# A change to a kernel

A Trainium2 kernel in raw Bass. Each change is traced through the code before it is run; then its result is given, and at the end why.

## The inputs

From the reference program:

~~~python
kernel_name = 'mk_adj_preln_d2_adj_r2_6b5831'
~~~

The reference program's inputs, by name, type and shape:

~~~text
x: float32 [128, 128, 256]
adj: int32 [128, 128, 128]
L0_gnn_W: float32 [256, 256]
L0_gnn_a: float32 [512, 1]
L1_gnn_attn_w: float32 [3, 512]
L1_gnn_attn_b: float32 [3]
L1_gnn_W1: float32 [3, 256, 1024]
L1_gnn_b1: float32 [3, 1024]
L1_gnn_W2: float32 [3, 1024, 256]
L1_gnn_b2: float32 [3, 256]
L1_gnn_g1: float32 [3, 256]
L1_gnn_beta1: float32 [3, 256]
L1_gnn_g2: float32 [3, 256]
L1_gnn_beta2: float32 [3, 256]
~~~

## The kernel

This version passes the check below. Parts that the changes do not touch are left out, as marked.

~~~python
from contextlib import ExitStack
import concourse.bass as bass
from concourse import mybir
F32 = mybir.dt.float32
F32R = mybir.dt.float32r
BF16 = mybir.dt.bfloat16
I32 = mybir.dt.int32
ALU = mybir.AluOpType
ACT = mybir.ActivationFunctionType
P = 128
D = 256
G = 4
B = 128
NG = B // G
L = 3
HID = 4 * D
MC = HID // P
DC = D // P
# ... lines 19 to 24 stand in the diff
    def __init__(self, i, a, b):
        self.i, self.a, self.b = i, a, b
# ... lines 27 to 35 left out
    def value(self):
        return self.i * self.a + self.b
def peeled(i, n):
    return isinstance(i, int) and i == n
def value(n):
    return n.value() if isinstance(n, At) else n
def here(k):
    return isinstance(k, At) or 0 <= k < NG
def seq(k, l):
    if isinstance(k, At):
        return k * L + ((L + 1) * l - L)
    at = L * k + (L + 1) * l
    return sum(L * kk + (L + 1) * ll < at for kk in range(NG) for ll in range(L))
# ... lines 49 to 53 left out
def some(n):
    return isinstance(n, At) or n > 0
def settle(eng, held, n):
    if isinstance(n, At):
        eng.sem_inc(held, 1)
MM2_LAG = 2
def build_program(nc, x, adj, W0, a0, attn_w, attn_b, W1, b1, W2, b2, g1, be1, g2, be2, out):
    ctx = ExitStack()
    with ctx:
        def sb(name, shape, dt=F32):
            return ctx.enter_context(nc.sbuf_tensor(name, [P] + shape, dt))
# ... lines 65 to 74 left out
        a0_row = sb("a0_row", [2, D])
        wij_row = sb("wij_row", [L, 2, D])
        b_att = sb("b_att", [L])
        g1_row = sb("g1_row", [L, D])
        bb_row = sb("bb_row", [L, D])
        g2_row = sb("g2_row", [L, D])
        be2_row = sb("be2_row", [L, D])
        g1_col = sb("g1_col", [L, DC])
# ... lines 83 to 88 stand in the diff
        ht_hi = sb("ht_hi", [2, DC, G * P], F32R)
        ht_lo = sb("ht_lo", [2, DC, G * P], F32R)
        x1 = sb("x1", [G, D])
        adj_sb = sb("adj_sb", [G, P], I32)
        mask0 = sb("mask0", [G, P], BF16)
# ... lines 94 to 100 stand in the diff
        x_lo = sb("x_lo", [G, D], F32R)
# ... lines 102 to 104 left out
        hn0 = sb("hn0", [G, D])
        h0_hi = sb("h0_hi", [DC, 2 * P], F32R)
        h0_lo = sb("h0_lo", [DC, 2 * P], F32R)
# ... lines 108 to 117 stand in the diff
                        rstd=sb(name + "_rstd", [G]), nmr=sb(name + "_nmr", [G]))
# ... lines 119 to 131 stand in the diff
        mask_park = nc.dram_tensor("mask_park", [NG, P, G * P], BF16, kind="Internal").ap()
        s = {}
        for name in (
            "const_in", "w0_in", "w1_hi_made", "w2_hi_made", "w2_split", "bb_made", "w1_biased", "b1_made",
            "const_made", "ident_zero", "w1_split", "w0_split", "hold_vector", "hold_sync",
# ... lines 137 to 147 stand in the diff
            "y_made", "yst_six", "yst_mv", "yst_ve", "yst_rstd", "yst_nmr", "y_norm", "y_scaled", "y_final",
# ... lines 149 to 153 left out
        s_mask = [sem(f"mask_in{l}") for l in range(L)]
# ... lines 155 to 177 left out
        def _(sp):
            def load_w1(l):
                sp.dma_start(w1_stage, W1[l].rearrange("(c p) n -> p c n", p=P)).then_inc(s_w1[l], 16)
            def load_w2(l):
                sp.dma_start(w2_stage, W2[l].rearrange("(c p) n -> p c n", p=P)).then_inc(s_w2[l], 16)
            sp.dma_start(x1[:], x_g[0]).then_inc(s["x_in"], 16)
            sp.dma_start(w0_stage, W0.rearrange("(c p) n -> p c n", p=P)).then_inc(s["w0_in"], 16)
            sp.dma_start(adj_sb[:], adj_g[0]).then_inc(s["adj_in"], 16)
            for t, src in ((a0_row, row(a0.rearrange("n o -> (n o)"), 2 * D)), (wij_row, row(attn_w.rearrange("l n -> (l n)"), L * 2 * D)),
# ... lines 187 to 191 left out
                sp.dma_start(dst, src).then_inc(s["const_in"], 16)
            with nc.allow_non_contiguous_dma(reason="three short columns, once"):
                sp.dma_start(g1_col[:], g1.rearrange("l (c p) -> p l c", p=P)).then_inc(s["const_in"], 16)
                sp.dma_start(be1_col[:], be1.rearrange("l (c p) -> p l c", p=P)).then_inc(s["const_in"], 16)
                sp.dma_start(b1_col[:], b1.rearrange("l (c p) -> p l c", p=P)).then_inc(s["const_in"], 16)
            sp.dma_start(b2_row, row(b2.rearrange("l n -> (l n)"), L * D)).then_inc(s["const_in"], 16)
            load_w1(0)
            load_w2(0)
            def load_layers():
                for l in range(1, L):
                    sp.wait_ge(s["w1_split"], l)
                    load_w1(l)
                    sp.wait_ge(s["w2_split"], l)
                    load_w2(l)
            def load_x(k):
                if not here(k):
                    return
                if some(k):
                    sp.wait_ge(s_x[0], value(k))
                settle(sp, s["hold_sync"], k)
                if some(k * 16):
                    sp.wait_ge(s["x1_out"], value(k * 16))
                settle(sp, s["hold_sync"], k * 16)
                sp.dma_start(x1[:], x_g[value(k)]).then_inc(s["x_in"], 16)
            def load_adj(k):
                if not here(k):
                    return
                if some(k * 2):
                    sp.wait_ge(s["mask_made"], value(k * 2))
                settle(sp, s["hold_sync"], k * 2)
                sp.dma_start(adj_sb[:], adj_g[value(k)]).then_inc(s["adj_in"], 16)
            def park_mask(k):
                if not here(k):
                    return
                sp.wait_ge(s["mask_made"], value(k * 2 + 2))
                settle(sp, s["hold_sync"], k * 2 + 2)
                sp.dma_start(mask_park[value(k)], mask_out[:].rearrange("p g m -> p (g m)")).then_inc(s["mask_parked"], 16)
            def store_x1(k):
                if not here(k):
                    return
                sp.wait_ge(s["x1_made"], value(k + 1))
                settle(sp, s["hold_sync"], k + 1)
                sp.dma_start(out_g[value(k)], x1[:]).then_inc(s["x1_out"], 16)
            def load_mask(k, l):
                if not here(k):
                    return
# ... lines 238 to 244 stand in the diff
                load_mask(i + 1, 0)
# ... lines 246 to 256 left out
            sp.wait_ge(s["out_added"], 16 * NG)
            sp.wait_ge(s["x1_out"], 16 * NG)
        @block.gpsimd
        def _(pool):
            pool.memset(ident[:], 0.0).then_inc(s["ident_zero"], 1)
            pool.wait_ge(s["ident_zero"], 1)
            pool.affine_select(out=ident[:], in_=ident[:], compare_op=ALU.not_equal, fill=1.0, base=0,
# ... lines 264 to 269 stand in the diff
                n = k if l is None else seq(k, l)
# ... lines 271 to 273 left out
            def x_low(k, l, half):
# ... lines 275 to 281 left out
                pool.tensor_tensor(x_lo[:, two], X[:, l, two], x_hi[:, two].bitcast(F32),
                                   ALU.subtract).then_inc(s["x_lo_made"], 1)
            def h_scale(k, l, half):
# ... lines 285 to 296 left out
                pool.tensor_tensor(H[:, k % 2, two], X[:, l, two], g1_row[:, l:l + 1, :].to_broadcast([P, 2, D]),
                                   ALU.mult).then_inc(s["h_scaled"], 1)
            def h_bias(k, l, half):
# ... lines 300 to 306 left out
                pool.tensor_tensor(H[:, k % 2, two], H[:, k % 2, two], bb_row[:, l:l + 1, :].to_broadcast([P, 2, D]),
                                   ALU.add).then_inc(s["h_res"], 1)
            def y_scale(k, l, half):
# ... lines 310 to 313 left out
                pool.tensor_tensor(H[:, k % 2, two], H[:, k % 2, two], g2_row[:, l:l + 1, :].to_broadcast([P, 2, D]),
                                   ALU.mult).then_inc(s["y_scaled"], 1)
            def w2_low(l):
                pool.wait_ge(s["w2_hi_made"], l + 1)
                pool.tensor_tensor(w2_lo[:, l], w2_stage, w2_hi[:, l].bitcast(F32),
                                   ALU.subtract).then_inc(s["w2_split"], 1)
            def a_low(k, l, m):
# ... lines 321 to 326 left out
                pool.tensor_tensor(a_lo[:, m % 2], A[:, m % 2], a_hi[:, m % 2].bitcast(F32),
                                   ALU.subtract).then_inc(s["a_split"], 1)
# ... lines 329 to 336 left out
            def iteration(i):
                for t in range(L):
                    ffn = pair(i, t, 0)
                    att = pair(i, t, -2)
                    mid = pair(i, t, -1)
# ... lines 342 to 413 left out
        def _(act):
# ... lines 415 to 424 left out
            def gelu(k, l, m):
# ... lines 426 to 434 left out
                act.activation(A[:, m % 2], ps_mm[m % 2][:], ACT.Gelu, bias=b1_col[:, l, m:m + 1]).then_inc(s["gelu_made"], 1)
# ... lines 436 to 457 left out
            def r_norm(k):
# ... lines 459 to 463 left out
                norm("r", "rst_", k, lambda g: X[:, 0, g], lambda g: x1[:, g], ACT.Relu, s_x[0])
            def x0_norm(k):
                if not here(k):
                    return
# ... lines 468 to 484 stand in the diff
                    return
                n = seq(k, l)
                act.wait_ge(s["p_turned"], value(n + 1))
                if some(n * 2):
                    act.wait_ge(s["agg_made"], value(n * 2))
                act.activation(pt_hi[:], ps_s[:], ACT.Copy).then_inc(s["p_hi_made"], 1)
# ... lines 491 to 498 left out
            def h0_high(k, half):
# ... lines 500 to 505 left out
                act.activation(h0_hi[:].rearrange("p c n -> p (c n)"), ps_0[:], ACT.Relu).then_inc(s["h0_hi_made"], 1)
            def wh_high(k, half):
# ... lines 508 to 512 left out
                if some(k * 2):
# ... lines 514 to 527 stand in the diff
                    return
                act.wait_ge(s["z_turned"], value(k + 1))
                if some(k * 2):
                    act.wait_ge(s["z_agg"], value(k * 2))
                act.activation(pt0_hi[:], ps_0[:], ACT.Copy).then_inc(s["z_hi_made"], 1)
            def elu_exp(k):
                if not here(k):
                    return
                act.wait_ge(s["z_out_made"], value(k * 2 + 2))
                act.activation(UE0[:].rearrange("p a g m -> p (a g m)"), hn0[:].rearrange("p g d -> p (g d)"),
                               ACT.Exp).then_inc(s["elu_exped"], 1)
            def iteration(i):
                for t in range(L):
                    ffn = pair(i, t, 0)
                    att = pair(i, t, -2)
                    mid = pair(i, t, -1)
                    post = pair(i, t, 1)
                    for m in range(MC):
                        gelu(*ffn, m)
                        if m == 0:
                            if t == 1:
# ... lines 549 to 561 stand in the diff
                            if t == 1:
                                p_high(*att)
                        if m == 5:
                            if t == 2:
                                ht_high(*mid, 1)
# ... lines 567 to 574 left out
                        if m == 0:
                            if t == 0:
                                h_norm(*mid)
                            if t == 1:
                                x0_norm(i + 2)
# ... lines 580 to 596 stand in the diff
                                p_high(*att)
                            if t == 1:
                                ht_high(*mid, 0)
# ... lines 600 to 602 left out
                        if m == 4:
# ... lines 604 to 606 left out
                            if t == 1:
                                wh_high(i + 2, 0)
# ... lines 609 to 614 stand in the diff
                        if m == 6:
                            if t == 0:
                                ht_high(*mid, 1)
# ... lines 618 to 628 left out
        def _(dve):
            stt, tt, ts = dve.scalar_tensor_tensor, dve.tensor_tensor, dve.tensor_scalar
            def w0_parts():
# ... lines 632 to 634 left out
                tt(w0_lo[:], w0_stage, w0_hi[:].bitcast(F32), ALU.subtract).then_inc(s["w0_split"], 1)
# ... lines 636 to 642 left out
            def biases():
                dve.wait_ge(s["const_in"], 16 * CONSTS)
                tt(bb_row[:].rearrange("p l n -> p (l n)"), bb_row[:].rearrange("p l n -> p (l n)"), b2_row,
                   ALU.add).then_inc(s["bb_made"], 1)
                dve.wait_ge(s["w1_biased"], L)
                b1 = b1_col[:].rearrange("p l m -> p (l m)")
                tt(b1, b1, ps_ht[:, 0:L * MC], ALU.add).then_inc(s["b1_made"], 1)
            def moments(name, n, src):
# ... lines 651 to 660 left out
                ts(st["ve"][:], st["mv"][:, :, 1], EPS, None, ALU.add).then_inc(s[short + "ve"], 1)
            def minus_mean(name, k, l=None):
# ... lines 663 to 667 left out
                stt(out=st["nmr"][:], in0=st["mv"][:, :, 0], scalar=-1.0, in1=st["rstd"][:],
                    op0=ALU.mult, op1=ALU.mult).then_inc(s[short + "nmr"], 1)
# ... lines 670 to 674 left out
            def r_moments(k):
                if not here(k):
                    return
                dve.wait_ge(s["x1_made"], value(k + 1))
                moments("r", k, lambda g: x1[:, g])
            def masks(k):
                if not here(k):
# ... lines 682 to 688 stand in the diff
                tt(kept, adj_sb[:], ident[:].rearrange("p (o m) -> p o m", o=1).to_broadcast([P, G, P]),
                   ALU.add).then_inc(s["adj_sum"], 1)
                dve.wait_ge(s["adj_sum"], value(k + 1))
                if some(k * 16):
                    dve.wait_ge(s["mask_parked"], value(k * 16))
                ts(mask_out[:], kept, 0.0, OFF, ALU.is_le, ALU.mult).then_inc(s["mask_made"], 1)
            def h0_low(k, half):
# ... lines 696 to 701 left out
                stt(out=h0_lo[:].rearrange("p c n -> p (c n)"), in0=ps_0[:], scalar=0.0,
                    in1=h0_hi[:].rearrange("p c n -> p (c n)").bitcast(F32),
                    op0=ALU.max, op1=ALU.subtract).then_inc(s["h0_split"], 1)
            def wh_scores(k, half):
# ... lines 706 to 711 left out
                if some(k):
                    dve.wait_ge(s["x1_made"], value(k))
                    settle(dve, s["hold_vector"], k)
# ... lines 715 to 721 stand in the diff
                if not here(k):
                    return
                n = k * 2 + half
                dve.wait_ge(s["wh_hi_made"], value(n + 1))
# ... lines 726 to 767 stand in the diff
                last.then_inc(s["z_top1"], 1)
                dve.wait_ge(s["z_top1"], value(k + 1))
                settle(dve, s["hold_vector"], k + 1)
                for g in range(G):
                    last = dve.match_replace(kept[:, g], top[:, 0, g], U0[:, g], -1.0)
                last.then_inc(s["z_rest"], 1)
                dve.wait_ge(s["z_rest"], value(k + 1))
# ... lines 775 to 777 left out
                last.then_inc(s["z_top2"], 1)
                dve.wait_ge(s["z_top2"], value(k + 1))
# ... lines 780 to 783 left out
            def z_low(k):
# ... lines 785 to 789 left out
                tt(pt0_lo[:], ps_0[:], pt0_hi[:].bitcast(F32), ALU.subtract).then_inc(s["z_split"], 1)
# ... lines 791 to 799 left out
            def elu_plus(k):
# ... lines 801 to 804 left out
                stt(out=x1[:].rearrange(flat), in0=hn0[:].rearrange(flat), scalar=0.0, in1=x1[:].rearrange(flat),
                    op0=ALU.max, op1=ALU.add).then_inc(s["elu_plus"], 1)
            def elu_minus(k):
# ... lines 808 to 812 left out
                ts(e, e, 1.0, -1.0, ALU.min, ALU.add).then_inc(s["elu_minus"], 1)
                dve.wait_ge(s["elu_minus"], value(k + 1))
                tt(xx, xx, e, ALU.add).then_inc(s["x1_made"], 1)
            def x_high(k, l):
# ... lines 817 to 822 left out
                dve.tensor_copy(x_hi[:], X[:, l]).then_inc(s["x_hi_made"], 1)
            def node_scores(k, l):
                if not here(k):
                    return
                n = seq(k, l)
                dve.wait_ge(s_x[l], value(k + 1))
                if some(n):
                    dve.wait_ge(s["p_turned"], value(n))
                    settle(dve, s["hold_vector"], n)
                for g in range(G):
                    for j in range(2):
                        last = dve.tensor_tensor_reduce(
                            out=junk[2 * g + j], in0=X[:, l, g], in1=wij_row[:, l, j], scale=1.0, scalar=0.0,
# ... lines 836 to 877 stand in the diff
                    return
                n = seq(k, l)
                dve.wait_ge(s["p_hi_made"], value(n + 1))
                if some(n * 2):
                    dve.wait_ge(s["agg_made"], value(n * 2))
                tt(pt_lo[:], ps_s[:], pt_hi[:].bitcast(F32), ALU.subtract).then_inc(s["p_split"], 1)
            def y1_sum(k, l, half):
                if not here(k):
                    return
                n = seq(k, l)
                dve.wait_ge(s["rden_made"], value(n + 1))
                dve.wait_ge(s["x_lo_made"], value(n * 2 + half + 1))
                dve.wait_ge(s["agg_made"], value(n * 2 + half + 1))
                for g in range(2):
                    j = 2 * half + g
                    last = stt(out=X[:, l, j], in0=ps_ag[:, g * D:(g + 1) * D], scalar=rden[:, j:j + 1], in1=X[:, l, j],
                               op0=ALU.mult, op1=ALU.add)
                last.then_inc(s["y1_made"], 1)
            def y1_moments(k, l):
# ... lines 897 to 899 left out
                dve.wait_ge(s["y1_made"], value(n * 2 + 2))
                moments("h", n, lambda g: X[:, l, g])
            def ht_low(k, l, d):
                if not here(k):
                    return
                n = seq(k, l) * 2 + d
                dve.wait_ge(s["ht_hi_made"], value(n + 1))
                tt(ht_lo[:, k % 2, d], ps_ht[:], ht_hi[:, k % 2, d].bitcast(F32), ALU.subtract).then_inc(s["ht_split"], 1)
# ... lines 908 to 923 left out
            def y_bias(k, l):
# ... lines 925 to 928 left out
                bias = be2_row[:, l:l + 1, :].to_broadcast([P, G, D])
                if l == L - 1:
                    tt(H[:, k % 2], H[:, k % 2], bias, ALU.add).then_inc(s["y_final"], 1)
# ... lines 932 to 937 left out
                tt(X[:, l + 1], H[:, k % 2], bias, ALU.add).then_inc(s_x[l + 1], 1)
            def iteration(i):
                for t in range(L):
                    before = pair(i, t, -3)
                    att = pair(i, t, -2)
                    mid = pair(i, t, -1)
                    post = pair(i, t, 1)
                    done = pair(i, t, 2)
                    for m in range(MC):
                        if m == 0:
# ... lines 948 to 955 left out
                            if t == 2:
                                y_bias(*done)
                                if peeled(i, -2):
                                    w1_low(0)
# ... lines 960 to 984 stand in the diff
                            if t == 0:
# ... lines 986 to 989 left out
                                elu_plus(i + 1)
# ... lines 991 to 1013 stand in the diff
                            if t == 0:
# ... lines 1015 to 1017 left out
                                p_low(*att)
# ... lines 1019 to 1024 stand in the diff
                                ht_low(*mid, 0)
                                minus_mean("r", i + 1)
                                y1_sum(*att, 0)
                                node_scores(*before)
# ... lines 1029 to 1036 stand in the diff
                                x_moments(i + 2)
                                y1_sum(*att, 1)
# ... lines 1039 to 1045 left out
                            if t == 2:
                                y1_sum(*att, 1)
                                y1_moments(*att)
# ... lines 1049 to 1055 stand in the diff
                return pe.matmul(dst, lo, v_hi, start=False, stop=final, skip_group_check=True)
            def mm1(k, l, m):
# ... lines 1058 to 1086 left out
            def turn_sj(k, l):
                if not here(k):
                    return
                n = seq(k, l)
# ... lines 1091 to 1104 stand in the diff
            def agg(k, l, half):
                if not here(k):
                    return
                n = seq(k, l)
                pe.wait_ge(s["p_split"], value(n + 1))
                pe.wait_ge(s["x_lo_made"], value(n * 2 + half + 1))
                if some(n * 2 + half):
                    pe.wait_ge(s["y1_made"], value(n * 2 + half))
                for g in range(2):
                    j = 2 * half + g
                    last = three_products(ps_ag[:, g * D:(g + 1) * D], pt_hi[:, j * P:(j + 1) * P], pt_lo[:, j * P:(j + 1) * P],
                                          x_hi[:, j], x_lo[:, j], g == 0, g == 1)
                last.then_inc(s["agg_made"], 1)
# ... lines 1118 to 1153 left out
            def wh(k, half):
# ... lines 1155 to 1160 left out
                for g in range(2):
                    for d in range(DC):
                        cols = slice(g * P, (g + 1) * P)
                        last = three_products(ps_0[:, g * D:(g + 1) * D], h0_hi[:, d, cols], h0_lo[:, d, cols],
                                              w0_hi[:, d], w0_lo[:, d], g == 0 and d == 0, g == 1 and d == DC - 1)
                last.then_inc(s["wh_made"], 1)
            def turn_e0(k):
# ... lines 1168 to 1176 stand in the diff
                pe.wait_ge(s["z_kept"], value(k + 1))
                for g in range(G):
                    last = pe.transpose(ps_0[:, g * P:(g + 1) * P], U0[:, g], ident[:])
# ... lines 1180 to 1191 left out
            def iteration(i):
                for t in range(L):
                    ffn = pair(i, t, 0)
                    att = pair(i, t, -2)
                    mid = pair(i, t, -1)
                    post = pair(i, t, 1)
                    for m in range(MC):
# ... lines 1199 to 1219 left out
                                wh(i + 2, 0)
# ... lines 1221 to 1229 stand in the diff
                                    w1_bias(2)
                            if t == 1:
                                agg(*att, 1)
# ... lines 1233 to 1239 left out
                        if m == 2:
                            if t == 0:
                                z_agg(i + 1, 1)
# ... lines 1243 to 1256 stand in the diff
                        if m == 6:
                            if t == 0:
                                turn_h(*mid, 1)
                                agg(*att, 1)
# ... lines 1261 to 1284 left out
~~~

## The check

Each version is built for the chip and then run in the instruction-level simulator with its race detector on. The run must end, and the outputs must be finite and agree with the reference within bounds. A version can fail by a data race, a semaphore race, a deadlock, NaN or inf, wrong values, a read of memory that it has not written, or a refusal by the build. The simulator fills memory that was never written with NaN and refuses most reads of bytes that still belong to an earlier tile. The race detector takes semaphore waits and drains, with what follows from them, as order. Queue order serves between TensorE's matmuls and transposes, except in the row-tile case below; on another engine it does not order a compute instruction's write after an earlier compute instruction's read, whatever the distance. It also counts as data races, when nothing orders them, two engines on one PSUM bank and 32-partition quadrant, reads included; two matmuls from different row tiles of one tiling mode into one bank and quadrant; and two Pool instructions in which different Q7 cores both read or both write the same 16 partitions, the cores being counted from each operand's start partition. A wait on an engine's compute instruction covers its earlier compute instructions. Most reads of SBUF or PSUM bytes last written under another tensor's name are refused, padding included.

## Change 1, to the kernel above

~~~diff
--- before.py
+++ after.py
@@ -19,6 +19,7 @@
 TOPK_ROUNDS = 2
 EPS = 1e-5
 SLOPE = 0.2
+RISE = 4.0
 OFF = -2.0 ** 100
 FIRST_STEADY, LAST_STEADY = 4, NG - 3
 class At:
@@ -83,6 +84,7 @@
         be1_col = sb("be1_col", [L, DC])
         b1_col = sb("b1_col", [L, MC])
         ident = sb("ident", [P])
+        ident_bf = sb("ident_bf", [P], BF16)
         minus_half = sb("minus_half", [G])
         X = sb("X", [L, G, D])
         H = sb("H", [2, G, D])
@@ -94,7 +96,7 @@
         mask_out = sb("mask_out", [G, P], BF16)
         mask_in = sb("mask_in", [L, G, P], BF16)
         U = sb("U", [G, P])
-        EB = sb("EB", [G, P])
+        junk_nodes = sb("junk_nodes", [G, D], BF16)
         pt_hi = sb("pt_hi", [G * P], F32R)
         pt_lo = sb("pt_lo", [G * P], F32R)
         x_hi = sb("x_hi", [G, D], F32R)
@@ -108,10 +110,10 @@
         wh_hi = sb("wh_hi", [G, D], F32R)
         wh_lo = sb("wh_lo", [G, D], F32R)
         UE0 = sb("UE0", [2, G, P])
-        U0, EB0 = UE0[:, 0], UE0[:, 1]
+        U0, kept = UE0[:, 0], UE0[:, 1]
         pt0_hi = sb("pt0_hi", [G * P], F32R)
         pt0_lo = sb("pt0_lo", [G * P], F32R)
-        junk = [t_[:, g].bitcast(BF16) for t_ in (U, EB) for g in range(G)]
+        junk = [junk_nodes[:, g] for g in range(G)] + [U[:, g].bitcast(BF16) for g in range(G)]
         junk0 = [UE0[:, 0, g].bitcast(BF16) for g in range(G)]
         def stats_of(name):
             return dict(six=sb(name + "_six", [G, 6]), mv=sb(name + "_mv", [G, 2]), ve=sb(name + "_ve", [G]),
@@ -119,13 +121,10 @@
         stats = {n: stats_of("st_" + n) for n in ("x", "r", "h", "y")}
         sij = sb("sij", [L, 2, G])
         sib = sb("sib", [L, G])
-        smax, ssum, smx, bias_a, bias_b, den, rden = (
-            sb("a_" + n, [G]) for n in ("smax", "ssum", "smx", "bias_a", "bias_b", "den", "rden"))
+        nmax, den, rden = (sb("a_" + n, [G]) for n in ("nmax", "den", "rden"))
         e0 = sb("e0", [2, G])
-        zmax, zsum, zmx, zbias_a, zbias_b, zden, zrden = (
-            sb("z_" + n, [G]) for n in ("smax", "ssum", "smx", "bias_a", "bias_b", "den", "rden"))
+        znmax, zden, zrden = (sb("z_" + n, [G]) for n in ("nmax", "den", "rden"))
         top = sb("top", [TOPK_ROUNDS, G, 8])
-        kept = EB0
         ps_mm = [bank("ps_mm0"), bank("ps_mm1")]
         ps_ff = [bank("ps_ff0"), bank("ps_ff1")]
         ps_s, ps_ag, ps_ht, ps_0 = bank("ps_s"), bank("ps_ag"), bank("ps_ht"), bank("ps_0")
@@ -137,11 +136,11 @@
             "hold_pool", "x_in", "adj_in", "mask_parked", "mask_made", "adj_sum", "x1_out", "out_added",
             "xst_six", "xst_mv", "xst_ve", "xst_rstd", "xst_nmr", "x_norm",
             "h0_turned", "h0_hi_made", "h0_split", "wh_made", "wh_hi_made", "wh_split", "e0_made",
-            "e0_turned", "z_scored", "z_summed", "z_maxed", "z_biased", "z_exped", "z_probs", "z_top1", "z_rest", "z_top2",
+            "e0_turned", "z_leaky", "z_maxed", "z_exped", "z_top1", "z_rest", "z_top2",
             "z_kept", "z_turned", "z_hi_made", "z_split", "z_agg", "z_rden_made",
             "z_out_made", "elu_exped", "elu_plus", "elu_minus", "x1_made",
             "rst_six", "rst_mv", "rst_ve", "rst_rstd", "rst_nmr",
-            "sij_made", "sib_made", "sj_turned", "scored", "summed", "maxed", "biased", "exped", "probs", "p_turned",
+            "sij_made", "sib_made", "sj_turned", "scores_leaky", "maxed", "exped", "p_turned",
             "p_hi_made", "p_split", "x_hi_made", "x_lo_made", "agg_made", "rden_made", "y1_made",
             "hst_six", "hst_mv", "hst_ve", "hst_rstd", "hst_nmr", "h_norm", "h_turned", "ht_hi_made", "ht_split",
             "h_scaled", "h_res", "mm1_made", "gelu_made", "a_hi_made", "a_split", "mm2_made",
@@ -238,7 +237,7 @@
                 sp.wait_ge(s["mask_parked"], value(k * 16 + 16))
                 settle(sp, s["hold_sync"], k * 16 + 16)
                 if not peeled(k, 0):
-                    sp.wait_ge(s["scored"], value(seq(k - 1, l) + 1))
+                    sp.wait_ge(s["sj_turned"], value(seq(k - 1, l) + 1))
                     settle(sp, s["hold_sync"], seq(k - 1, l) + 1)
                 sp.dma_start(mask_in[:, l].rearrange("p g m -> p (g m)"), mask_park[value(k)]).then_inc(s_mask[l], 16)
             def iteration(i):
@@ -264,6 +263,7 @@
                                pattern=[[-1, P]], channel_multiplier=1).then_inc(s["const_made"], 1)
             pool.memset(minus_half[:], -0.5).then_inc(s["const_made"], 1)
             pool.wait_ge(s["const_made"], 2)
+            pool.tensor_copy(ident_bf[:], ident[:]).then_inc(s["const_made"], 1)
             def rstd(name, k, l=None):
                 if not here(k):
                     return
@@ -468,17 +468,26 @@
                 if some(k):
                     act.wait_ge(s["x1_made"], value(k))
                 norm("x", "xst_", k, lambda g: hn0[:, g], lambda g: x1[:, g], ACT.Identity, s["x_norm"])
+            def leaky(k, l):
+                if not here(k):
+                    return
+                n = seq(k, l)
+                act.wait_ge(s["sj_turned"], value(n + 1))
+                act.wait_ge(s["sib_made"], value(n + 1))
+                if some(n):
+                    act.wait_ge(s["p_turned"], value(n))
+                for g in range(G):
+                    last = act.activation(U[:, g], ps_s[:, g * P:(g + 1) * P], ACT.Relu, bias=sib[:, l, g:g + 1], scale=RISE)
+                last.then_inc(s["scores_leaky"], 1)
             def exps(k, l):
                 if not here(k):
                     return
                 n = seq(k, l)
-                act.wait_ge(s["biased"], value(n + 1))
+                act.wait_ge(s["maxed"], value(n + 1))
                 if some(n):
-                    act.wait_ge(s["probs"], value(n))
-                for g in range(G):
-                    act.activation(EB[:, g], U[:, g], ACT.Exp, bias=bias_b[:, g:g + 1], scale=SLOPE)
-                for g in range(G):
-                    last = act.activation(U[:, g], U[:, g], ACT.Exp, bias=bias_a[:, g:g + 1])
+                    act.wait_ge(s["rden_made"], value(n))
+                for g in range(G):
+                    last = act.activation(U[:, g], U[:, g], ACT.Exp, bias=nmax[:, g:g + 1], scale=-1.0, accum_out=den[:, g:g + 1])
                 last.then_inc(s["exped"], 1)
             def p_high(k, l):
                 if not here(k):
@@ -514,14 +523,21 @@
                     act.wait_ge(s["z_agg"], value(k * 2))
                 act.activation(wh_hi[:, 2 * half:2 * half + 2].rearrange("p g d -> p (g d)"), ps_0[:],
                                ACT.Copy).then_inc(s["wh_hi_made"], 1)
+            def z_leaky(k):
+                if not here(k):
+                    return
+                act.wait_ge(s["e0_turned"], value(k + 1))
+                if some(k):
+                    act.wait_ge(s["x1_made"], value(k))
+                for g in range(G):
+                    last = act.activation(U0[:, g], ps_0[:, g * P:(g + 1) * P], ACT.Relu, bias=e0[:, 0, g:g + 1], scale=RISE)
+                last.then_inc(s["z_leaky"], 1)
             def z_exps(k):
                 if not here(k):
                     return
-                act.wait_ge(s["z_biased"], value(k + 1))
-                for g in range(G):
-                    act.activation(EB0[:, g], U0[:, g], ACT.Exp, bias=zbias_b[:, g:g + 1], scale=SLOPE)
-                for g in range(G):
-                    last = act.activation(U0[:, g], U0[:, g], ACT.Exp, bias=zbias_a[:, g:g + 1])
+                act.wait_ge(s["z_maxed"], value(k + 1))
+                for g in range(G):
+                    last = act.activation(U0[:, g], U0[:, g], ACT.Exp, bias=znmax[:, g:g + 1], scale=-1.0, accum_out=zden[:, g:g + 1])
                 last.then_inc(s["z_exped"], 1)
             def z_high(k):
                 if not here(k):
@@ -549,13 +565,17 @@
                                 if peeled(i, -1):
                                     w1_high(2)
                         if m == 2:
-                            if t in (0, 2):
+                            if t == 0:
                                 exps(*att)
+                                elu_exp(i + 1)
                             if t == 1:
                                 h_norm(*mid)
                         if m == 3:
                             if t == 1:
                                 exps(*att)
+                            if t == 2:
+                                exps(*att)
+                                z_exps(i + 2)
                         if m == 4:
                             if t == 0:
                                 ht_high(*mid, 0)
@@ -580,17 +600,17 @@
                             if t == 2:
                                 wh_high(i + 2, 1)
                         if m == 1:
+                            if t in (0, 2):
+                                leaky(*att)
                             if t == 2:
                                 if peeled(i, -2):
                                     w2_high(0)
                         if m == 2:
-                            if t == 0:
-                                elu_exp(i + 1)
-                            if t == 1:
+                            if t == 1:
+                                leaky(*att)
                                 h0_high(i + 2, 0)
                             if t == 2:
-                                z_exps(i + 2)
-                                p_high(*att)
+                                z_leaky(i + 2)
                                 ht_high(*mid, 0)
                         if m == 3:
                             if t == 0:
@@ -609,6 +629,7 @@
                                 y_norm(*post)
                             if t == 2:
                                 y_norm(*post)
+                                p_high(*att)
                         if m == 5:
                             if t == 1:
                                 ht_high(*mid, 1)
@@ -682,7 +703,7 @@
                     return
                 dve.wait_ge(s["adj_in"], value(k * 16 + 16))
                 if peeled(k, 0):
-                    dve.wait_ge(s["const_made"], 2)
+                    dve.wait_ge(s["const_made"], 3)
                 ts(mask0[:], adj_sb[:], 0.0, OFF, ALU.is_le, ALU.mult).then_inc(s["mask_made"], 1)
                 if some(k):
                     dve.wait_ge(s["x1_made"], value(k))
@@ -715,7 +736,7 @@
                 for g in range(2):
                     for j in range(2):
                         last = dve.tensor_tensor_reduce(
-                            out=junk0[2 * g + j], in0=ps_0[:, g * D:(g + 1) * D], in1=a0_row[:, j], scale=1.0, scalar=0.0,
+                            out=junk0[2 * g + j], in0=ps_0[:, g * D:(g + 1) * D], in1=a0_row[:, j], scale=RISE if j == 0 else 1.0, scalar=0.0,
                             op0=ALU.mult, op1=ALU.add, accum_out=e0[:, j, 2 * half + g:2 * half + g + 1])
                 last.then_inc(s["e0_made"], 1)
             def wh_low(k, half):
@@ -726,42 +747,24 @@
                 tt(wh_lo[:, 2 * half:2 * half + 2].rearrange("p g d -> p (g d)"), ps_0[:],
                    wh_hi[:, 2 * half:2 * half + 2].rearrange("p g d -> p (g d)").bitcast(F32),
                    ALU.subtract).then_inc(s["wh_split"], 1)
-            def z_scores(k):
-                if not here(k):
-                    return
-                dve.wait_ge(s["mask_made"], value(k * 2 + 1))
-                settle(dve, s["hold_vector"], k * 2 + 1)
-                dve.wait_ge(s["e0_turned"], value(k + 1))
+            def z_max(k):
+                if not here(k):
+                    return
+                dve.wait_ge(s["z_leaky"], value(k + 1))
                 settle(dve, s["hold_vector"], k + 1)
-                if some(k):
-                    dve.wait_ge(s["x1_made"], value(k))
-                settle(dve, s["hold_vector"], k)
-                for g in range(G):
-                    last = dve.tensor_tensor_reduce(out=U0[:, g], in0=ps_0[:, g * P:(g + 1) * P], in1=mask0[:, g], scale=1.0,
-                                                    scalar=-3e38, op0=ALU.add, op1=ALU.max, accum_out=zmax[:, g:g + 1])
-                last.then_inc(s["z_scored"], 1)
-                dve.wait_ge(s["z_scored"], value(k + 1))
-                tt(zsum[:], zmax[:], e0[:, 0], ALU.add).then_inc(s["z_summed"], 1)
-                dve.wait_ge(s["z_summed"], value(k + 1))
-                stt(out=zmx[:], in0=zsum[:], scalar=SLOPE, in1=zsum[:], op0=ALU.mult, op1=ALU.max).then_inc(s["z_maxed"], 1)
-                dve.wait_ge(s["z_maxed"], value(k + 1))
-                tt(zbias_a[:], e0[:, 0], zmx[:], ALU.subtract)
-                stt(out=zbias_b[:], in0=e0[:, 0], scalar=SLOPE, in1=zmx[:], op0=ALU.mult,
-                    op1=ALU.subtract).then_inc(s["z_biased"], 1)
-            def z_probs(k):
+                for g in range(G):
+                    last = dve.tensor_tensor_reduce(out=U0[:, g], in0=ps_0[:, g * P:(g + 1) * P], in1=U0[:, g], scale=-SLOPE, scalar=3e38,
+                                                    op0=ALU.add, op1=ALU.min, accum_out=znmax[:, g:g + 1])
+                last.then_inc(s["z_maxed"], 1)
+            def z_recip(k):
                 if not here(k):
                     return
                 dve.wait_ge(s["z_exped"], value(k + 1))
-                for g in range(G):
-                    last = stt(out=U0[:, g], in0=U0[:, g], scalar=1.0, in1=EB0[:, g], op0=ALU.mult, op1=ALU.max,
-                               accum_out=zden[:, g:g + 1])
-                last.then_inc(s["z_probs"], 1)
-                dve.wait_ge(s["z_probs"], value(k + 1))
                 dve.reciprocal(zrden[:], zden[:]).then_inc(s["z_rden_made"], 1)
             def z_topk(k):
                 if not here(k):
                     return
-                dve.wait_ge(s["z_probs"], value(k + 1))
+                dve.wait_ge(s["z_exped"], value(k + 1))
                 settle(dve, s["hold_vector"], k + 1)
                 for g in range(G):
                     last = dve.max(top[:, 0, g], U0[:, g])
@@ -836,42 +839,24 @@
                             op0=ALU.mult, op1=ALU.add, accum_out=sij[:, l, j, g:g + 1])
                 last.then_inc(s["sij_made"], 1)
                 dve.wait_ge(s["sij_made"], value(n + 1))
-                ts(sib[:, l], sij[:, l, 0], b_att[:, l:l + 1], None, ALU.add).then_inc(s["sib_made"], 1)
-            def scores(k, l):
-                if not here(k):
-                    return
-                n = seq(k, l)
-                dve.wait_ge(s_mask[l], value(k * 16 + 16))
-                settle(dve, s["hold_vector"], k * 16 + 16)
-                dve.wait_ge(s["sj_turned"], value(n + 1))
+                ts(sib[:, l], sij[:, l, 0], b_att[:, l:l + 1], RISE, ALU.add, ALU.mult).then_inc(s["sib_made"], 1)
+            def scores_max(k, l):
+                if not here(k):
+                    return
+                n = seq(k, l)
+                dve.wait_ge(s["scores_leaky"], value(n + 1))
                 settle(dve, s["hold_vector"], n + 1)
-                if some(n):
-                    dve.wait_ge(s["p_turned"], value(n))
-                settle(dve, s["hold_vector"], n)
-                dve.wait_ge(s["sib_made"], value(n + 1))
-                settle(dve, s["hold_vector"], n + 1)
-                for g in range(G):
-                    last = dve.tensor_tensor_reduce(out=U[:, g], in0=ps_s[:, g * P:(g + 1) * P], in1=mask_in[:, l, g], scale=1.0,
-                                                    scalar=-3e38, op0=ALU.add, op1=ALU.max, accum_out=smax[:, g:g + 1])
-                last.then_inc(s["scored"], 1)
-                dve.wait_ge(s["scored"], value(n + 1))
-                tt(ssum[:], smax[:], sib[:, l], ALU.add).then_inc(s["summed"], 1)
-                dve.wait_ge(s["summed"], value(n + 1))
-                stt(out=smx[:], in0=ssum[:], scalar=SLOPE, in1=ssum[:], op0=ALU.mult, op1=ALU.max).then_inc(s["maxed"], 1)
-                dve.wait_ge(s["maxed"], value(n + 1))
-                tt(bias_a[:], sib[:, l], smx[:], ALU.subtract)
-                stt(out=bias_b[:], in0=sib[:, l], scalar=SLOPE, in1=smx[:], op0=ALU.mult,
-                    op1=ALU.subtract).then_inc(s["biased"], 1)
-            def probs(k, l):
+                for g in range(G):
+                    last = dve.tensor_tensor_reduce(out=U[:, g], in0=ps_s[:, g * P:(g + 1) * P], in1=U[:, g], scale=-SLOPE, scalar=3e38,
+                                                    op0=ALU.add, op1=ALU.min, accum_out=nmax[:, g:g + 1])
+                last.then_inc(s["maxed"], 1)
+            def recip(k, l):
                 if not here(k):
                     return
                 n = seq(k, l)
                 dve.wait_ge(s["exped"], value(n + 1))
-                for g in range(G):
-                    last = stt(out=U[:, g], in0=U[:, g], scalar=1.0, in1=EB[:, g], op0=ALU.mult, op1=ALU.max,
-                               accum_out=den[:, g:g + 1])
-                last.then_inc(s["probs"], 1)
-                dve.wait_ge(s["probs"], value(n + 1))
+                if some(n * 2):
+                    dve.wait_ge(s["y1_made"], value(n * 2))
                 dve.reciprocal(rden[:], den[:]).then_inc(s["rden_made"], 1)
             def p_low(k, l):
                 if not here(k):
@@ -960,25 +945,23 @@
                                 minus_mean("h", *mid)
                                 node_scores(*att)
                                 wh_scores(i + 2, 1)
-                                scores(*att)
                         if m == 1:
                             x_high(*att)
                             if t == 0:
                                 z_low(i + 1)
-                            if t == 1:
-                                scores(*att)
                             if t == 2:
                                 wh_low(i + 2, 1)
                                 y_sum(*post)
-                                z_scores(i + 2)
                         if m == 2:
                             if t == 0:
-                                scores(*att)
+                                scores_max(*att)
                             if t == 1:
                                 h0_low(i + 2, 0)
-                            if t == 2:
+                                scores_max(*att)
+                            if t == 2:
+                                scores_max(*att)
+                                z_max(i + 2)
                                 y_moments(*post)
-                                probs(*att)
                                 if peeled(i, -1):
                                     w1_low(2)
                         if m == 3:
@@ -991,23 +974,21 @@
                             if t == 1:
                                 y_moments(*post)
                                 masks(i + 2)
-                                probs(*att)
                                 wh_scores(i + 2, 0)
-                            if t == 2:
-                                z_probs(i + 2)
                         if m == 4:
                             if t == 0:
-                                probs(*att)
                                 elu_minus(i + 1)
                                 minus_mean("y", *post)
+                                recip(*att)
                             if t == 1:
                                 minus_mean("y", *post)
                                 ht_low(*mid, 0)
-                                p_low(*att)
-                            if t == 2:
-                                p_low(*att)
+                                recip(*att)
+                            if t == 2:
                                 ht_low(*mid, 0)
                                 minus_mean("y", *post)
+                                recip(*att)
+                                z_recip(i + 2)
                                 if peeled(i, -2):
                                     w1_low(1)
                         if m == 5:
@@ -1019,6 +1000,8 @@
                                 if peeled(i, -1):
                                     biases()
                             if t in (1, 2):
+                                p_low(*att)
+                            if t == 1:
                                 y1_sum(*att, 0)
                         if m == 6:
                             if t == 0:
@@ -1029,8 +1012,9 @@
                             if t == 1:
                                 wh_low(i + 2, 0)
                             if t == 2:
+                                ht_low(*mid, 1)
+                                y1_sum(*att, 0)
                                 z_topk(i + 2)
-                                ht_low(*mid, 1)
                         if m == 7:
                             if t == 0:
                                 ht_low(*mid, 1)
@@ -1049,7 +1033,7 @@
             schedule(iteration, dve)
         @block.tensor
         def _(pe):
-            pe.wait_ge(s["const_made"], 2)
+            pe.wait_ge(s["const_made"], 3)
             def three_products(dst, hi, lo, v_hi, v_lo, first, final):
                 pe.matmul(dst, hi, v_hi, start=first, stop=False, skip_group_check=True)
                 pe.matmul(dst, hi, v_lo, start=False, stop=False, skip_group_check=True)
@@ -1091,14 +1075,17 @@
                 pe.wait_ge(s["sij_made"], value(n + 1))
                 if some(n):
                     pe.wait_ge(s["p_split"], value(n))
-                for g in range(G):
-                    last = pe.transpose(ps_s[:, g * P:(g + 1) * P], sij[:, l, 1, g:g + 1].to_broadcast([P, P]), ident[:])
-                last.then_inc(s["sj_turned"], 1)
+                pe.wait_ge(s_mask[l], value(k * 16 + 16))
+                for g in range(G):
+                    pe.matmul(ps_s[:, g * P:(g + 1) * P], sij[:, l, 1, g:g + 1].to_broadcast([P, P]), ident[:], is_transpose=True,
+                              start=(g == 0), stop=False, skip_group_check=True)
+                pe.matmul(ps_s[:], ident_bf[:], mask_in[:, l].rearrange("p g m -> p (g m)"), start=False, stop=True,
+                          skip_group_check=True).then_inc(s["sj_turned"], 1)
             def turn_p(k, l):
                 if not here(k):
                     return
                 n = seq(k, l)
-                pe.wait_ge(s["probs"], value(n + 1))
+                pe.wait_ge(s["exped"], value(n + 1))
                 for g in range(G):
                     last = pe.transpose(ps_s[:, g * P:(g + 1) * P], U[:, g], ident[:])
                 last.then_inc(s["p_turned"], 1)
@@ -1168,9 +1155,12 @@
                 if not here(k):
                     return
                 pe.wait_ge(s["wh_split"], value(k * 2 + 2))
-                for g in range(G):
-                    last = pe.transpose(ps_0[:, g * P:(g + 1) * P], e0[:, 1, g:g + 1].to_broadcast([P, P]), ident[:])
-                last.then_inc(s["e0_turned"], 1)
+                pe.wait_ge(s["mask_made"], value(k * 2 + 1))
+                for g in range(G):
+                    pe.matmul(ps_0[:, g * P:(g + 1) * P], e0[:, 1, g:g + 1].to_broadcast([P, P]), ident[:], is_transpose=True,
+                              start=(g == 0), stop=False, skip_group_check=True)
+                pe.matmul(ps_0[:], ident_bf[:], mask0[:].rearrange("p g m -> p (g m)"), start=False, stop=True,
+                          skip_group_check=True).then_inc(s["e0_turned"], 1)
             def turn_z(k):
                 if not here(k):
                     return
@@ -1221,9 +1211,9 @@
                         if m == 5:
                             if t == 1:
                                 turn_p(*att)
+                        if m == 6:
                             if t == 2:
                                 agg(*att, 1)
-                        if m == 6:
                             if t == 0:
                                 agg(*att, 0)
                                 if peeled(i, -1):
@@ -1243,14 +1233,13 @@
                             if t == 2:
                                 if peeled(i, -2):
                                     w1_bias(1)
-                        if m == 3:
+                        if m == 4:
                             if t == 2:
                                 turn_p(*att)
-                        if m == 4:
-                            if t == 2:
-                                agg(*att, 0)
                                 turn_h(*mid, 1)
                         if m == 5:
+                            if t == 2:
+                                agg(*att, 0)
                             if t == 1:
                                 turn_h(*mid, 1)
                                 agg(*att, 0)
~~~

### Trace

1. Hunks in order.
- Constants gain `RISE = 4.0`. SBUF gains `ident_bf` (256 B per partition) and `junk_nodes` (2048 B), and loses `EB` (2048 B) and eight 16 B statistics. `kept` is now `UE0[:, 1]`. `junk` moves to `junk_nodes` and `U`.
- Semaphores: `scored/summed/biased/probs` and their z twins go; `scores_leaky` and `z_leaky` come.
- SP: the `mask_in` reload waits on `sj_turned`. Pool: a third `const_made`.
- ACT: `leaky`, `z_leaky`, one exp pass with `accum_out`; slots move.
- DVE: `scores_max`, `z_max`, `recip`, `z_recip`; RISE folded into `e0[:,0]` and `sib`.
- PE: the masks are added in `ps_s` and `ps_0` by a bf16 matmul after four transposes; `turn_p` and `agg` slots move.

2. Algebra. With s = si + sj, leaky(s) = 0.2(s + relu(4s)). `sib` is (sij0 + b_att)·4, `U` is relu(4·ps + sib), and then (ps + U)·(-0.2) with a min. That is -(leaky(s) - 0.2·si), and the missing term is constant along a softmax row. Exp with `scale=-1.0, bias=nmax` gives exp(value - max). For z, `e0[:,0]` is scaled by 4 through `scale=RISE if j == 0`, and `e0[:,1]` is not. The result is the same.

3. Masked entries. ps = sj - 2^100 rounds to -2^100, the relu gives 0, and exp of about -2.5e29 is 0. `mask0` lacks the diagonal, so can a row be wholly masked? Then all entries equal +0.2·2^100 and nmax is that same number, so every exp is exp(0) = 1. The old `EB0` branch also gave 1 there. No inf arises; 3e38 exceeds 2.5e29.

4. PSUM bits. `start=(g == 0)` clears the bank once; g = 1..3 write disjoint 128-column pieces whose bits are clear, so they overwrite. The final 512-column matmul has `start=False` and must add. The Trainium skill's PSUM page says an fp32 transpose does set the bits; only bf16 or fp8 output transposes were the exception. `sij`, `e0` and `ident` are fp32, so the bits are set and the mask is added. 512 fp32 fill exactly one bank. `ident_bf.T @ mask` is the mask, exact since -2^100 fits bf16.

5. `ident_bf`: Pool waits `const_made` 2, then copies and increments to 3; PE waits 3 before any work. All of `ident` is written and waited for before the copy, so the Q7 cores are not at issue. The pool's wait at 2 cannot be met by the third increment, which comes after it.

6. `mask_in`. For k = 0, l = 0, PE waits `s_mask[0]` ≥ 16. The load for k = 1 waits `sj_turned` ≥ seq(0,0)+1 = 1, and that increment sits on the matmul reading the mask. Middle and last trips have the same form, so at most one load per semaphore is in flight.

7. `mask0` is now read by PE, while `masks(k+1)` overwrites it before waiting `x1_made`. Does anything hold it? `z_max(k)`, in t = 2 of iteration k-2, waits `z_leaky`, whose ACT instructions waited `e0_turned`. `masks(k+1)` comes at t = 1 of iteration k-1, later on DVE. The write is ordered. The read is after `mask_made` ≥ 2k+1.

8. `U`. `node_scores(n)` puts junk for g = 2,3 there after `p_turned` ≥ n. `leaky(n)` waits `sib_made` n+1, which follows all of it. Then `scores_leaky` → `maxed` → `exped` → `turn_p`. Each passes to the next; there is no gap. `junk_nodes[:, g]` holds 256 bf16, as does `U[:, g]` after the bitcast.

9. `ps_s`: ACT reads, then DVE after `scores_leaky`; `turn_p` follows `exped`, which follows `maxed`. The next `turn_sj` waits `p_split`. In `ps_0`, `turn_e0` waits `wh_split` 2k+2, past the DVE and ACT reads. `z_leaky` then `z_max` are serial. No two engines meet in a bank.

10. Small tiles. `den`: ACT rewrites after `rden_made` ≥ n. `rden`: `recip` waits `y1_made` ≥ 2n, the removed `probs` self-wait being replaced. `nmax`: `scores_max` follows `leaky`, which waited `p_turned` n, past the previous exps. `zden` and `zrden`: `z_exped` follows `z_maxed` of the same k, which covers all earlier DVE reads. `znmax`: `z_leaky` covers the earlier ACT exps.

11. `kept`: `masks(k)` reads it, and `match_replace` later writes it on DVE. The old order came through `z_biased` and ACT; now `z_top1` ≥ k+1 is a wait on a later DVE instruction and covers the read. `U0`: `z_leaky` waits `x1_made` ≥ k, past the `UE0` reads of the ELU; the `junk0` writes precede `wh_split`.

12. Stalls at t = 2: `leaky` ACT m1, `scores_max` and `z_max` DVE m2, with `z_leaky` in ACT's later m2 group; `exps` and `z_exps` ACT m3; `turn_p` PE m4, `p_high` ACT m4, `p_low` DVE m5, `agg 0` PE m5, `y1_sum 0` DVE m6, `agg 1` PE m6, `y1_sum 1` DVE m7. Each consumer sits at or after its producer. `turn_h(mid,1)` at m4 needs `ht_low(0)`, which stands before `recip` in DVE m4.

13. At t = 1, `leaky` precedes `h0_high` on ACT, while DVE does `h0_low` then `scores_max`: no cycle. `p_high` at ACT m4 against `turn_p` at PE m5 is unchanged, and `turn_p` needs only `exped` from m3.

14. At t = 0, `elu_exp` moves ahead within m2 and waits `z_out_made` 2k+2. The slot of the last z output on DVE is left out. PE's `z_agg(i+1, 1)` is at m2, and gelu 2 has been issued before `elu_exp`. Gelu 3 was behind this wait before too; only items inside ACT's m2 are newly held. No printed line makes a cycle.

15. Operands: `scores_max` has one PSUM and one SBUF input. ACT reads PSUM with fp32 [P,1] biases. Both operands of the mask matmul are bf16. The declared sizes of the SBUF tensors change by 256 + 2048 - 2048 - 128 = +128 B; the total cannot be formed.

16. Weighing. No fault follows from the printed lines. The riskiest access is the accumulating mask matmul onto transposed data, closed by `start=(g == 0)` with fp32 transposes. Next is PE's read of `mask0`, closed by `act.wait_ge(s["e0_turned"], value(k + 1))`. The residual doubt is the partly hidden slot order. The forecast is that it passes.

Verdict before the run: it passes the check (chance of passing: 76 in 100).

### Result

The version passed the check. It also gave the right result on a Trainium2 chip.

## Why change 1 passed

A near version failed with a data race:

~~~text
RaceCondition: Single-core race (core 0)
WRITE(junk_nodes) without proper synchronization with prior op WRITE(junk_nodes) which is DVE instruction #85, but this WRITE is only synchronized with DVE instructions through #84.
Prior Instruction I-4289 : DVE TENSOR_TENSOR_REDUCE wait:S[x_ready0]>=1 out=[dt.bfloat16@junk_nodes_set:[[1024, 128], [1, 256]], dt.float32@sij_set:[[24, 128], [1, 1]]] in=[dt.float32@X_set:[[3072, 128], [1, 256]], dt.float32@wij_row_set:[[1536, 128], [1, 256]], 0, 1] isa_opcode=174 verify=True op_name=TENSOR_TENSOR_REDUCE rd1_en=True subdim=0 shape=CustomDveShape.TTSS imm2=0.0 row=1 perf_max=0 stateful=False 
[cut]
~~~

From that version to this one:

~~~diff
--- before.py
+++ after.py
@@ -114,4 +114,5 @@
         pt0_hi = sb("pt0_hi", [G * P], F32R)
         pt0_lo = sb("pt0_lo", [G * P], F32R)
+        junk = [junk_nodes[:, g] for g in range(G)] + [U[:, g].bitcast(BF16) for g in range(G)]
         junk0 = [UE0[:, 0, g].bitcast(BF16) for g in range(G)]
         def stats_of(name):
@@ -829,8 +830,11 @@
                 n = seq(k, l)
                 dve.wait_ge(s_x[l], value(k + 1))
+                if some(n):
+                    dve.wait_ge(s["p_turned"], value(n))
+                    settle(dve, s["hold_vector"], n)
                 for g in range(G):
                     for j in range(2):
                         last = dve.tensor_tensor_reduce(
-                            out=junk_nodes[:, g], in0=X[:, l, g], in1=wij_row[:, l, j], scale=1.0, scalar=0.0,
+                            out=junk[2 * g + j], in0=X[:, l, g], in1=wij_row[:, l, j], scale=1.0, scalar=0.0,
                             op0=ALU.mult, op1=ALU.add, accum_out=sij[:, l, j, g:g + 1])
                 last.then_inc(s["sij_made"], 1)
~~~

The place where this could most easily have broken is the scratch output of `node_scores`. Its eight `tensor_tensor_reduce` calls run with no wait between them, and `sij_made` is incremented only on the last. Removing `EB` took away half of the old scratch space.

The passing version keeps eight separate destinations. `out=junk[2 * g + j]` gives indices 0 to 3 to `junk_nodes[:, 0..3]` and 4 to 7 to `U[:, 0..3]`. The near version wrote `out=junk_nodes[:, g]` for both values of `j`, so two neighbouring DVE instructions wrote the same 256 bf16 elements. Its message says so: WRITE against prior WRITE of `junk_nodes`, the prior being DVE #85 and the later one ordered only through #84. The later instruction is cut off. It is likely g = 0, j = 1, since the prior one carries the wait that stands before the loop.

The rule comes from the message: on DVE, queue order does not order a write after an earlier write. Whether the chip would suffer from that pair was not run.

Using `U` has its own price, paid by `dve.wait_ge(s["p_turned"], value(n))`: PE has finished reading the previous `U` before scratch lands there. Between calls, the wait on `sij_made` ≥ n + 1 orders the old scratch writes before the next ones.

The trace in hindsight. The forecast was right. Step 8 came nearest: it placed the g = 2,3 scratch in `U` after `p_turned` and before `leaky`, and that holds. It checked only the size of `junk_nodes[:, g]` (256 bf16). It never asked whether two of the eight unwaited writes share a slice, which is the risk the near version shows, so the pass was not fully argued. Step 12 on `turn_h` and step 14 on the z output slot rested on left-out lines. The pass settles those slot-order doubts and the mask accumulation of step 4, the latter on the chip as well.

To carry over. When a change removes or reshapes a scratch buffer for unused outputs, list the destination slice of every DVE instruction between two waits and check that no two coincide; where scratch borrows a live tile, find the wait that covers that tile's last reader.
